# A change to a kernel

A Trainium2 kernel in Tile for eight cores. Each change is traced through the code before it is run; then its result is given, and at the end why.

## The inputs

From the reference program:

~~~python
kernel_name = 'mk_decoder_preln_d1_seqx_r8_a9c4f9'
~~~

The reference program's inputs, by name, type and shape, before any split over the cores:

~~~text
x: bfloat16 [32, 100, 256]
ctx_512: bfloat16 [32, 1444, 64]
L0_attn_Wq: bfloat16 [256, 256]
L0_attn_bq: bfloat16 [256]
L0_attn_Wk: bfloat16 [256, 256]
L0_attn_bk: bfloat16 [256]
L0_attn_Wv: bfloat16 [256, 256]
L0_attn_bv: bfloat16 [256]
L0_attn_Wg: bfloat16 [256, 256]
L0_attn_bg: bfloat16 [256]
L0_attn_Wo: bfloat16 [256, 256]
L0_attn_bo: bfloat16 [256]
L0_attn_gn_w: bfloat16 [256]
L0_attn_gn_b: bfloat16 [256]
L0_attn_decay: bfloat16 [16]
L0_xattn_Wq: bfloat16 [2048, 256]
L0_xattn_w_kc_q: bfloat16 [16, 128, 192]
L0_xattn_w_kc_kv: bfloat16 [16, 128, 64]
L0_xattn_W_qr: bfloat16 [16, 192, 64]
L0_xattn_W_kr: bfloat16 [16, 64, 64]
L0_xattn_Wo: bfloat16 [256, 2048]
L0_ffn_w1: bfloat16 [704, 256]
L0_ffn_w2: bfloat16 [704, 256]
L0_ffn_w3: bfloat16 [256, 704]
~~~

## The kernel

This version passes the check below. Lines that stand in the diff are not repeated here, as marked.

~~~python
import numpy as np
import ml_dtypes
import concourse.bass as bass
import concourse.tile as tile
from concourse import mybir
BF = mybir.dt.bfloat16
F32 = mybir.dt.float32
ALU = mybir.AluOpType
AF = mybir.ActivationFunctionType
AX = mybir.AxisListType
N_CORES = 8
B, S, E, H, HD = 4, 100, 256, 16, 16
K, DQ, R, DC, L = 128, 192, 64, 64, 1444
# ... lines 14 to 20 stand in the diff
    ax = ("core_a", "core_b", "hbm")
    return {
        "x": (ax, None, None),
        "ctx_512": (ax, None, None),
        "L0_xattn_Wo": (None, ax),
        "L0_xattn_w_kc_kv": (ax, None, None),
        "L0_ffn_w1": (ax, None),
        "L0_ffn_w2": (ax, None),
        "L0_ffn_w3": (None, ax),
    }
def _rope_tables(length, dim):
    inv = (1.0 / 10000.0 ** (np.arange(0, dim, 2, dtype=np.float32) / np.float32(dim))).astype(np.float32)
    f = np.arange(length, dtype=np.float32)[:, None] * inv[None, :]
    return np.repeat(np.sin(f), 2, axis=-1), np.repeat(np.cos(f), 2, axis=-1)
def _bf(a):
    return np.ascontiguousarray(a).astype(ml_dtypes.bfloat16)
# ... lines 37 to 45 stand in the diff
    cq = cos[:, q]
    sq = np.where((q < 96)[None], sin[:, far], -sin[:, far])
    qt = np.stack([cq, sq], 0).transpose(2, 0, 3, 1)
    sin, cos = _rope_tables(L, DC)
    sg = np.concatenate([-sin[:, :32], sin[:, 32:]], -1)
    kt = np.zeros((128, 2, LT, DC), np.float32)
    for n, t in enumerate((cos, sg)):
        kt[:, n, :LMAIN] = t[: 128 * LMAIN].reshape(128, LMAIN, DC)
        kt[:LTAIL, n, LMAIN] = t[128 * LMAIN:]
    c["c2"] = _bf(np.concatenate([qt.reshape(128, -1), kt.reshape(128, -1)], 1))
    return c
def kernel(tc, ins, outs):
    nc = tc.nc
    V, G, A, T, SY = nc.vector, nc.gpsimd, nc.scalar, nc.tensor, nc.sync
    out = outs[0]
    consts = {k: nc.inline_tensor(v, name="tab_" + k) for k, v in _constants().items()}
    import contextlib
    st = contextlib.ExitStack()
    with st:
        wp = st.enter_context(tc.sbuf_pool(name="wp", bufs=1))
        wk = st.enter_context(tc.sbuf_pool(name="wk", bufs=2))
        w1p = st.enter_context(tc.sbuf_pool(name="w1p", bufs=1))
        ms = st.enter_context(tc.psum_pool(name="ms", bufs=2))
        sc = st.enter_context(tc.psum_pool(name="sc", bufs=2))
        avp = st.enter_context(tc.psum_pool(name="avp", bufs=1))
        rot = [0]
        spread = [True]
        def psum(shape, dt=F32):
            n = int(np.prod(shape[1:]))
            rot[0] += 1
            if spread[0] and rot[0] % 2:
                t = sc.tile([128, 1024 if dt == F32 else 2048], dt, name="s", tag="s")
            else:
                t = ms.tile([128, 512 if dt == F32 else 1024], dt, name="mt", tag="mt")
            ap = t[0:shape[0], 0:n]
            if len(shape) == 3:
                ap = ap.rearrange("p (a b) -> p a b", a=shape[1])
            return ap
        def nat(key, t, sl):
# ... lines 85 to 126 stand in the diff
        SY.dma_start(out=wkv[:], in_=ins["L0_xattn_w_kc_kv"][:, :, :].rearrange("h k d -> k h d"))
        w12n = wp.tile([FP, 2, E], BF, name="w12n")
        SY.dma_start(out=w12n[:, 0, :], in_=ins["L0_ffn_w1"][:, :])
# ... lines 130 to 174 stand in the diff
            V.bn_aggr(out=mv[:], in_=stt[:])
# ... lines 176 to 182 stand in the diff
                T.transpose(p[:, k, :], src[:, k * 128:(k + 1) * 128], ident[0:S, 0:S])
            evac(eng, dst[:], p)
        wa = wp.tile([128, 2, 8, 3, 128], BF, name="wa", tag="t12")
        def prep_a():
            for g in range(8):
                ps = [psum([128, 2, DQ]) for _ in range(2)]
                for k in range(2):
                    for s_ in range(2):
                        for t in range(2):
                            T.matmul(ps[t][:, k, :], wxq[64 * t:64 * t + 64, g, s_, k * 128:(k + 1) * 128],
# ... lines 193 to 198 stand in the diff
            G.memset(wqb[0:64, :, :, :, 64:128].bitcast(F32), 0.0)
            G.memset(wqb[64:128, :, :, :, 0:64].bitcast(F32), 0.0)
            for t in range(2):
                o = 64 * t
# ... lines 203 to 216 stand in the diff
                for k in range(2):
                    T.transpose(p[:, t, k * 128:(k + 1) * 128], wxo[:, k, t * 128:(t + 1) * 128], ident)
            woT = wp.tile([128, 2, E], BF, name="woT")
            V.tensor_copy(out=woT[:], in_=p)
            p = psum([128, E])
            for t in range(2):
                T.matmul(p[64 * t:64 * t + 64, :], wkv[:, t, :], woT[:, t, :], start=True, stop=True)
            V.tensor_copy(out=pay[:, PM:PM + E], in_=p)
            p = psum([128, 4, FP], BF)
            for n in range(2):
                for k in range(2):
                    T.transpose(p[:, 2 * n + k, :], w12n[:, n, k * 128:(k + 1) * 128], ident[0:FP, 0:FP])
            V.tensor_copy(out=pay[:, P1:P1 + 4 * FP], in_=p.rearrange("p a b -> p (a b)"))
            p = psum([FP, 2, 128], BF)
            for k in range(2):
                T.transpose(p[:, k, :], w3n[:, k, :], ident)
            V.tensor_copy(out=pay[0:FP, P3:P3 + E], in_=p.rearrange("p a b -> p (a b)"))
# ... lines 234 to 239 stand in the diff
        def prep_ffn():
            gs = wp.tile([128, 3], F32, name="gs")
            V.tensor_reduce(out=gs[:], in_=gat[:, :, PS:PS + 6].bitcast(F32).rearrange("p r n -> p n r"), axis=AX.X, op=ALU.add)
            p = psum([128, 3])
            T.matmul(p, onesf[:], gs[:], start=True, stop=True)
            thr = wp.tile([128, 2, 3], F32, name="thr")
            V.tensor_scalar(out=thr[:, 0, :], in0=p, scalar1=1.0 / (FH * E), scalar2=FFN_EPS, op0=ALU.mult, op1=ALU.add)
            V.tensor_scalar(out=thr[:, 1, :], in0=thr[:, 0, :], scalar1=-0.5, scalar2=None, op0=ALU.mult)
            V.tensor_scalar(out=thr[:, 0, :], in0=thr[:, 0, :], scalar1=0.5, scalar2=None, op0=ALU.mult)
            for n, (o, w, np_) in enumerate(((P1, 176, 128), (P2, 176, 128), (P3, 256, FP))):
                src = gat[0:np_, :, o:o + w]
# ... lines 251 to 270 stand in the diff
                for c in range(4):
                    for k in range(2):
# ... lines 273 to 289 stand in the diff
            for i in range(4):
                pr = psum([S, 4, S])
                for c in range(4):
                    T.matmul(pr[:, c, :], qk[32 * i:32 * i + 32, 1, c, :], qk[32 * i:32 * i + 32, 0, c, :], start=True, stop=True)
                V.tensor_tensor(out=rd[:, 4 * i:4 * i + 4, :], in0=pr, in1=dmat[:, 4 * i:4 * i + 4, :], op=ALU.mult)
            pa = psum([S, H, HD + 1])
            for h in range(H):
# ... lines 297 to 305 stand in the diff
            V.tensor_tensor(out=sm[:, 3, :], in0=a[:, :, HD], in1=a[:, :, HD], op=ALU.mult)
            V.tensor_scalar(out=sm[:, 3, :], in0=sm[:, 3, :], scalar1=1.0, scalar2=LN_EPS, op0=ALU.max, op1=ALU.mult)
# ... lines 308 to 332 stand in the diff
            for m in range(6):
                p = psum([128, 4, S])
                for j in range(4):
                    g, c = divmod(4 * m + j, 3)
                    for k in range(2):
                        T.matmul(p[:, j, :], wa[:, k, g, c, :], xnT[:, k, :], start=(k == 0), stop=(k == 1))
                src = p
                if eng is A:
                    qb = wk.tile([128, 4, S], BF, name="qb")
                    A.copy(out=qb[:], in_=p)
                    src = qb[:]
                o = m % 3
                for u in range(2):
                    V.tensor_tensor(out=uv[:, u, 4 * m:4 * m + 4, :], in0=src, in1=qtab[:, u, o:o + 4, :], op=ALU.mult)
            qr = wk.tile([128, 2, 4, S], BF, name="qr")
            for m in range(2):
                p = psum([128, 4, S])
                for j in range(4):
                    g = 4 * m + j
                    for u in range(2):
                        for c in range(3):
                            T.matmul(p[:, j, :], wqb[:, u, g, c, :], uv[:, u, 3 * g + c, :], start=(u == 0 and c == 0), stop=(u == 1 and c == 2))
                evac(eng, qr[:, m], p)
            for m in range(2):
# ... lines 357 to 368 stand in the diff
            eng.tensor_tensor(out=t1[:], in0=ctn[:, b], in1=ktab[:, 0], op=ALU.mult)
            eng.tensor_tensor(out=t2[:, :, 0:32], in0=ctn[:, b, :, 32:64], in1=ktab[:, 1, :, 0:32], op=ALU.mult)
            eng.tensor_tensor(out=t2[:, :, 32:64], in0=ctn[:, b, :, 0:32], in1=ktab[:, 1, :, 32:64], op=ALU.mult)
            kd = w1p.tile([128, LT, 2, DC], BF, name="kd")
            eng.tensor_tensor(out=kd[:, :, 0, :], in0=t1[:], in1=t2[:], op=ALU.add)
            eng.tensor_copy(out=kd[:, :, 1, :], in_=kd[:, :, 0, :])
            eng.tensor_copy(out=kvr[:, b, :, 0:DC], in_=kd[:, :, 0, :])
            for g in range(2):
                p = psum([128, 6, 128], BF)
                for c in range(6):
# ... lines 379 to 434 stand in the diff
            V.tensor_tensor(out=x2[:, b, :], in0=po, in1=x1[:, b, :], op=ALU.add)
# ... lines 436 to 442 stand in the diff
            for hf in range(2):
                ps = []
                for w in range(2):
                    p = psum([FP, 4, S])
                    for c in range(4):
                        for k in range(2):
                            o = w * 176 + k * FP
                            T.matmul(p[:, c, :], tq[:, 4 * hf + c, o:o + FP], xnT[:, k, :], start=(k == 0), stop=(k == 1))
                    ps.append(p)
                th = wk.tile([FP, 4, S], F32, name="fth")
                A.activation(out=th[:], in_=ps[0], func=AF.Tanh, scale=-0.5)
                V.scalar_tensor_tensor(out=hid[:, 4 * hf:4 * hf + 4, :], in0=th[:], scalar=1.0, in1=ps[1], op0=ALU.add, op1=ALU.mult)
            po = psum([S, E])
# ... lines 456 to 479 stand in the diff
        ffn(0, V)
        cns[2] = attention(2)
# ... lines 482 to 489 stand in the diff
        ev2 = [wp.tile([S, 2, N_CORES, E], BF, name="ev%d" % i, tag=("t8", "t12")[i]) for i in range(2)]
        ev = [ev2[b // 2][:, b % 2] for b in range(B)]
        ov = out[:, :, :].rearrange("(r b) s e -> s r b e", b=B)
        with tc.collective(replica_groups=[list(range(8))], shared_outs=[e[:] for e in ev2], sems=B) as cc:
            for b in range(B):
                cc.remote_dma_broadcast_einops(ev[b], ys[b][:], remote_sem=cc.sems[b], repeat="R p f -> S p R f")
            for b in range(B):
                cc.wait_inc(cc.sems[b], 16, acquire=[ev[b]])
                SY.dma_start(out=ov[:, :, b, :], in_=ev[b])
~~~

## The check

Each version is built for the chip and then run in the instruction-level simulator with its race detector on. The run must end, and the outputs must be finite and agree with the reference within bounds. A version can fail by a data race, a semaphore race, a deadlock, NaN or inf, wrong values, a read of memory that it has not written, or a refusal by the build. The simulator fills memory that was never written with NaN and refuses most reads of bytes that still belong to an earlier tile. Tile gives a tile its slot at its first write; tiles of one tag take their slots in the order in which the code first writes them, while other ready work may be reordered; a deadlock over slots is found when the kernel is built.

## Change 1, to the kernel above

~~~diff
--- before.py
+++ after.py
@@ -14,7 +14,7 @@
 FH, FC, FP = 704, 8, 88
 LT, LMAIN, LTAIL = 12, 11, 36
 PM, P1, P2, P3, PS, PW = 0, 256, 432, 608, 864, 872
-NCH = 13
+NCH = 14
 LN_EPS = 1e-5
 FFN_EPS = 1e-8
 def input_shard_spec():
@@ -37,9 +37,11 @@
 def _constants():
     c = {}
     d = np.arange(S)[None, :] - np.arange(S)[:, None]
+    sel = np.zeros((128, 2 * S), np.float32)
+    sel[0, :S], sel[0, S:] = 1.0, 2.0
     dm = np.zeros((128, 2 * S), np.float32)
     dm[:S] = np.stack([np.maximum(d, 0), (d >= 0).astype(np.float32)], 1).reshape(S, 2 * S)
-    c["c1"] = _bf(np.concatenate([np.eye(128, dtype=np.float32), dm], 1))
+    c["c1"] = _bf(np.concatenate([np.eye(128, dtype=np.float32), dm, sel], 1))
     sin, cos = _rope_tables(S, DQ)
     q = 3 * (np.arange(128)[:, None] % 64) + np.arange(6)[None, :] % 3
     far = (q + 96) % DQ
@@ -85,42 +87,45 @@
             SY.dma_start(out=t[sl] if sl is not None else t[:], in_=ins["L0_attn_" + key][:, :].rearrange("(k p) n -> p k n", p=128))
         xt = wp.tile([S, B, E], BF, name="xt")
         SY.dma_start(out=xt[:, 0, :], in_=ins["x"][0])
-        c1 = wp.tile([128, 128 + 2 * S], BF, name="c1")
+        c1 = wp.tile([128, 128 + 4 * S], BF, name="c1")
         A.dma_start(out=c1[:], in_=consts["c1"][:, :])
         wqn = wp.tile([128, 2, E], BF, name="wqn")
         wkn = wp.tile([128, 2, E], BF, name="wkn")
+        brow = wp.tile([128, 7, E], BF, name="brow")
+        dec = wp.tile([S, H], BF, name="dec")
+        wvg = wp.tile([128, 2, 2 * E], BF, name="wvg")
         nat("Wq", wqn, None)
         A.dma_start(out=wkn[:], in_=ins["L0_attn_Wk"][:, :].rearrange("(k p) n -> p k n", p=128))
-        brow = wp.tile([128, 7, E], BF, name="brow")
-        dec = wp.tile([S, H], BF, name="dec")
-        G.dma_start(out=dec[:], in_=ins["L0_attn_decay"][None, :].to_broadcast([S, H]))
-        for n, key in enumerate(("bq", "bk", "bv", "bg", "bo", "gn_w", "gn_b")):
-            (A if n < 2 else G).dma_start(out=brow[:, n, :], in_=ins["L0_attn_" + key][None, :].to_broadcast([128, E]))
-        wvg = wp.tile([128, 2, 2 * E], BF, name="wvg")
         nat("Wv", wvg, (slice(None), slice(None), slice(0, E)))
         nat("Wg", wvg, (slice(None), slice(None), slice(E, 2 * E)))
-        wkq = wp.tile([128, 8, 2, DQ], BF, name="wkq")
-        SY.dma_start(out=wkq[:], in_=ins["L0_xattn_w_kc_q"][:, :, :].rearrange("(g t) (p s) q -> (t p) g (s q)", t=2, s=2))
+        for n, key in enumerate(("bq", "bk", "bv", "bg", "bo", "gn_w", "gn_b")):
+            if n == 2:
+                A.dma_start(out=dec[:], in_=ins["L0_attn_decay"][None, :].to_broadcast([S, H]))
+            A.dma_start(out=brow[:, n, :], in_=ins["L0_attn_" + key][None, :].to_broadcast([128, E]))
+        wkq = wp.tile([128, 8, 2, DQ], BF, name="wkq", tag="t6")
         wxq = wp.tile([128, 8, 2, E], BF, name="wxq", tag="t8")
+        wkqv = ins["L0_xattn_w_kc_q"][:, :, :].rearrange("(g t) (p s) q -> (t p) g (s q)", t=2, s=2)
         wxqv = ins["L0_xattn_Wq"][:, :].rearrange("(g p s) n -> p g (s n)", g=8, s=2)
         for hh in range(2):
+            SY.dma_start(out=wkq[:, 4 * hh:4 * hh + 4].rearrange("p g s n -> p g (s n)"), in_=wkqv[:, 4 * hh:4 * hh + 4])
             SY.dma_start(out=wxq[:, 4 * hh:4 * hh + 4].rearrange("p g s n -> p g (s n)"), in_=wxqv[:, 4 * hh:4 * hh + 4])
         won = wp.tile([128, 2, E], BF, name="won")
         nat("Wo", won, None)
         wqc = wp.tile([128, 8, 3, 64], BF, name="wqc")
         SY.dma_start(out=wqc[:].rearrange("p g t r -> p g (t r)"), in_=ins["L0_xattn_W_qr"][:, :, :].rearrange("(g t) (p s) r -> (t p) g (s r)", t=2, s=3))
+        ctn = wp.tile([128, B, LT, DC], BF, name="ctn")
+        V.memset(ctn[:, :, LMAIN, :], 0.0)
         c2 = wp.tile([128, 12 * S + 2 * LT * DC], BF, name="c2")
         SY.dma_start(out=c2[:], in_=consts["c2"][:, :])
+        SY.dma_start(out=ctn[:, 0:1, 0:LMAIN, :], in_=ins["ctx_512"][0:1, 0:128 * LMAIN, :].rearrange("b (p c) d -> p b c d", p=128))
+        SY.dma_start(out=ctn[0:LTAIL, :, LMAIN, :], in_=ins["ctx_512"][:, 128 * LMAIN:, :].rearrange("b p d -> p b d"))
         wkrn = wp.tile([128, 8, 128], BF, name="wkrn")
-        G.memset(wkrn[:].bitcast(F32), 0.0)
+        V.memset(wkrn[:].bitcast(F32), 0.0)
         wkr = ins["L0_xattn_W_kr"][:, :, :].rearrange("(p t) d r -> t d p r", t=2)
         SY.dma_start(out=wkrn[0:64, :, 0:64], in_=wkr[0])
         SY.dma_start(out=wkrn[64:128, :, 64:128], in_=wkr[1])
-        ctn = wp.tile([128, B, LT, DC], BF, name="ctn")
-        G.memset(ctn[:, :, LMAIN, :], 0.0)
-        SY.dma_start(out=ctn[:, 0:1, 0:LMAIN, :], in_=ins["ctx_512"][0:1, 0:128 * LMAIN, :].rearrange("b (p c) d -> p b c d", p=128))
-        SY.dma_start(out=ctn[0:LTAIL, :, LMAIN, :], in_=ins["ctx_512"][:, 128 * LMAIN:, :].rearrange("b p d -> p b d"))
         SY.dma_start(out=xt[:, 1:, :], in_=ins["x"][1:].rearrange("b s e -> s b e"))
+        SY.dma_start(out=ctn[:, 1:, 0:LMAIN, :], in_=ins["ctx_512"][1:, 0:128 * LMAIN, :].rearrange("b (p c) d -> p b c d", p=128))
         wxo = wp.tile([128, 2, 256], BF, name="wxo")
         SY.dma_start(out=wxo[:], in_=ins["L0_xattn_Wo"][:, :].rearrange("(k p) n -> p k n", p=128))
         wkv = wp.tile([128, 2, DC], BF, name="wkv")
@@ -130,45 +135,51 @@
         SY.dma_start(out=w12n[:, 1, :], in_=ins["L0_ffn_w2"][:, :])
         w3n = wp.tile([128, 2, FP], BF, name="w3n")
         SY.dma_start(out=w3n[:], in_=ins["L0_ffn_w3"][:, :].rearrange("(k p) n -> p k n", p=128))
-        SY.dma_start(out=ctn[:, 1:, 0:LMAIN, :], in_=ins["ctx_512"][1:, 0:128 * LMAIN, :].rearrange("b (p c) d -> p b c d", p=128))
         ident = c1[:, 0:128]
-        dtab = c1[0:S, 128:].rearrange("p (a b) -> p a b", a=2)
+        dtab = c1[0:S, 128:128 + 2 * S].rearrange("p (a b) -> p a b", a=2)
+        sel1 = c1[:, 128 + 2 * S:128 + 3 * S]
+        sel2 = c1[:, 128 + 3 * S:128 + 4 * S]
         qtab = c2[:, 0:12 * S].rearrange("p (u c s) -> p u c s", u=2, c=6)
         ktab = c2[:, 12 * S:].rearrange("p (u c d) -> p u c d", u=2, c=LT)
         mhalf = wp.tile([128, H], F32, name="mhalf")
         G.memset(mhalf[:], -0.5)
         onesf = wp.tile([128, 128], F32, name="onesf")
-        G.memset(onesf[:], 1.0)
+        x1 = wp.tile([S, B, E], F32, name="x1")
+        v1 = [wp.tile([S, H, HD + 1], BF, name="v1_%d" % b) for b in range(B)]
+        V.memset(v1[0][:, :, HD:], 1.0)
+        qz = [wp.tile([128, 2, 8, S], BF, name="qz%d" % b) for b in range(B)]
         wpad = wp.tile([128, 2, 2, 16, 32], BF, name="wpad")
-        V.memset(wpad[:].bitcast(F32), 0.0)
-        bpad = wp.tile([128, 2, 16, 32], BF, name="bpad")
-        V.memset(bpad[:].bitcast(F32), 0.0)
-        for n, w in enumerate((wqn, wkn)):
-            wv_ = w[:].rearrange("p k (h d) -> p k h d", d=16)
-            bv_ = brow[:, n, :].rearrange("p (h d) -> p h d", d=16)
-            scl = 0.25 if n == 0 else 1.0
-            V.tensor_scalar(out=wpad[:, n, :, :, 0:16], in0=wv_, scalar1=scl, scalar2=None, op0=ALU.mult)
-            V.tensor_scalar(out=bpad[:, n, :, 0:16], in0=bv_, scalar1=scl, scalar2=None, op0=ALU.mult)
-        bt = psum([128, 8, 128], BF)
-        for n in range(2):
-            for c in range(4):
-                T.transpose(bt[:, n * 4 + c, :], bpad[:, n, 4 * c:4 * c + 4, :].rearrange("p h d -> p (h d)"), ident)
+        bpad = wp.tile([128, 2, 16, 32], BF, name="bpad", tag="t2")
         bcol = wp.tile([128, 8], F32, name="bcol")
-        V.tensor_copy(out=bcol[:], in_=bt[:, :, 0])
         dmat = wp.tile([S, H, S], BF, name="dmat")
         darg = wp.tile([S, H, S], F32, name="darg", tag="t10")
-        decv = dec[:].rearrange("p (c i) -> p i c", c=4)
-        for i in range(4):
-            G.tensor_tensor(out=darg[:, 4 * i:4 * i + 4], in0=dtab[:, 0:1, :].to_broadcast([S, 4, S]),
-                            in1=decv[:, i, :].unsqueeze(2).to_broadcast([S, 4, S]), op=ALU.mult)
-        A.activation(out=dmat[:], in_=darg[:], func=AF.Exp)
-        V.tensor_tensor(out=dmat[:], in0=dmat[:], in1=dtab[:, 1:2, :].to_broadcast([S, H, S]), op=ALU.mult)
+        def prep_r():
+            V.memset(wpad[:].bitcast(F32), 0.0)
+            V.memset(bpad[:].bitcast(F32), 0.0)
+            for n, w in enumerate((wqn, wkn)):
+                wv_ = w[:].rearrange("p k (h d) -> p k h d", d=16)
+                bv_ = brow[:, n, :].rearrange("p (h d) -> p h d", d=16)
+                scl = 0.25 if n == 0 else 1.0
+                V.tensor_scalar(out=wpad[:, n, :, :, 0:16], in0=wv_, scalar1=scl, scalar2=None, op0=ALU.mult)
+                V.tensor_scalar(out=bpad[:, n, :, 0:16], in0=bv_, scalar1=scl, scalar2=None, op0=ALU.mult)
+            bt = psum([128, 8, 128], BF)
+            for n in range(2):
+                for c in range(4):
+                    T.transpose(bt[:, n * 4 + c, :], bpad[:, n, 4 * c:4 * c + 4, :].rearrange("p h d -> p (h d)"), ident)
+            V.tensor_copy(out=bcol[:], in_=bt[:, :, 0])
+        def prep_d():
+            decv = dec[:].rearrange("p (c i) -> p i c", c=4)
+            for i in range(4):
+                V.tensor_tensor(out=darg[:, 4 * i:4 * i + 4], in0=dtab[:, 0:1, :].to_broadcast([S, 4, S]),
+                                in1=decv[:, i, :].unsqueeze(2).to_broadcast([S, 4, S]), op=ALU.mult)
+            A.activation(out=dmat[:], in_=darg[:], func=AF.Exp)
+            V.tensor_tensor(out=dmat[:], in0=dmat[:], in1=dtab[:, 1:2, :].to_broadcast([S, H, S]), op=ALU.mult)
         def evac(eng, out, in_):
             if eng is A:
                 A.copy(out=out, in_=in_)
             else:
                 eng.tensor_copy(out=out, in_=in_)
-        def layernorm(src, dst):
+        def layernorm(src, dst, eng=None):
             stt = wk.tile([S, 6], F32, name="st6")
             V.bn_stats(out=stt[:], in_=src)
             mv = wk.tile([S, 2], F32, name="mv")
@@ -176,7 +187,7 @@
             rs = wk.tile([S, 2], F32, name="rs")
             V.tensor_scalar(out=rs[:, 0:1], in0=mv[:, 1:2], scalar1=LN_EPS, scalar2=None, op0=ALU.add)
             G.tensor_tensor(out=rs[:, 1:2], in0=rs[:, 0:1], in1=mhalf[0:S, 0:1], op=ALU.pow)
-            V.tensor_scalar(out=dst, in0=src, scalar1=mv[:, 0:1], scalar2=rs[:, 1:2], op0=ALU.subtract, op1=ALU.mult)
+            (eng or V).tensor_scalar(out=dst, in0=src, scalar1=mv[:, 0:1], scalar2=rs[:, 1:2], op0=ALU.subtract, op1=ALU.mult)
         def transpose_tok(src, dst, eng):
             p = psum([128, 2, S], BF)
             for k in range(2):
@@ -193,6 +204,15 @@
                                      wkq[64 * t:64 * t + 64, g, s_, :], start=(s_ == 0), stop=(s_ == 1))
                 for t in range(2):
                     A.copy(out=wa[:, :, g, :, 64 * t:64 * t + 64], in_=ps[t].rearrange("p k (q s) -> p k s q", s=3))
+        def rsqrt(y, v, tmp):
+            I32 = mybir.dt.int32
+            V.tensor_scalar(out=tmp.bitcast(I32), in0=v.bitcast(I32), scalar1=1, scalar2=None, op0=ALU.logical_shift_right)
+            V.tensor_scalar(out=y.bitcast(I32), in0=tmp.bitcast(I32), scalar1=-1, scalar2=0x5f3759df, op0=ALU.mult, op1=ALU.add)
+            V.tensor_scalar(out=v, in0=v, scalar1=-0.5, scalar2=None, op0=ALU.mult)
+            for _ in range(2):
+                V.tensor_tensor(out=tmp, in0=y, in1=y, op=ALU.mult)
+                V.tensor_tensor(out=tmp, in0=tmp, in1=v, op=ALU.mult)
+                V.scalar_tensor_tensor(out=y, in0=tmp, scalar=1.5, in1=y, op0=ALU.add, op1=ALU.mult)
         wkrT = wp.tile([128, 8, 128], BF, name="wkrT")
         wqb = wp.tile([128, 2, 8, 3, 128], BF, name="wqb")
         def prep_q():
@@ -203,14 +223,14 @@
                 V.tensor_copy(out=wqb[o:o + 64, 0, :, :, o:o + 64], in_=wqc[o:o + 64])
                 for hf in range(2):
                     d0, s0 = o + 32 * hf, o + 32 * (1 - hf)
-                    V.tensor_copy(out=wqb[d0:d0 + 32, 1, :, :, o:o + 64], in_=wqc[s0:s0 + 32])
+                    G.tensor_copy(out=wqb[d0:d0 + 32, 1, :, :, o:o + 64], in_=wqc[s0:s0 + 32])
             p = psum([128, 8, 128], BF)
             for i in range(8):
                 T.transpose(p[:, i, :], wkrn[:, i, :], ident)
             V.tensor_copy(out=wkrT[:], in_=p)
         gat = wp.tile([128, 8, PW], BF, name="gat")
         def prep_shared():
-            pay = wp.tile([128, PW], BF, name="pay")
+            pay = wp.tile([128, PW], BF, name="pay", tag="t2")
             G.memset(pay[:].bitcast(F32), 0.0)
             p = psum([128, 2, E], BF)
             for t in range(2):
@@ -234,6 +254,7 @@
             psf = pay[:, PS:PS + 6].bitcast(F32)
             V.tensor_reduce(out=psf[0:FP, 0:2], in_=w12n[:], axis=AX.X, op=ALU.add, apply_absolute_value=True)
             V.tensor_reduce(out=psf[:, 2:3], in_=w3n[:].rearrange("p c n -> p (c n)"), axis=AX.X, op=ALU.add, apply_absolute_value=True)
+            G.memset(onesf[:], 1.0)
             with tc.collective(replica_groups=[list(range(8))], shared_outs=[gat[:]], sems=1) as cc:
                 cc.remote_dma_broadcast_einops(gat[:].bitcast(mybir.dt.int32), pay[:].bitcast(mybir.dt.int32), remote_sem=cc.sems[0], repeat="R p f -> S p R f")
                 cc.wait_inc(cc.sems[0], 16, acquire=[gat[:]])
@@ -251,20 +272,14 @@
                 dst = tq[0:np_, :, o - P1:o - P1 + w]
                 V.tensor_scalar(out=dst, in0=src, scalar1=thr[0:np_, 0, n:n + 1], scalar2=None, op0=ALU.is_gt)
                 V.tensor_scalar(out=src, in0=src, scalar1=thr[0:np_, 1, n:n + 1], scalar2=None, op0=ALU.is_lt)
-                G.tensor_tensor(out=dst, in0=src, in1=dst, op=ALU.subtract)
+                for r in range(0, 8, 2):
+                    G.tensor_tensor(out=dst[:, r:r + 2], in0=src[:, r:r + 2], in1=dst[:, r:r + 2], op=ALU.subtract)
         tq = wp.tile([128, 8, PS - P1], BF, name="tq", tag="t10")
-        x1 = wp.tile([S, B, E], F32, name="x1")
-        x2 = x1
-        v1 = [wp.tile([S, H, HD + 1], BF, name="v1_%d" % b) for b in range(B)]
-        for b in range(B):
-            G.memset(v1[b][:, :, HD:], 1.0)
-        qpT = wp.tile([128, 8, B * S], BF, name="qpT")
-        def retention(b, eng):
+        def retention_a(b, eng):
             xn = wk.tile([S, E], BF, name="xn")
-            layernorm(xt[:, b, :], xn[:])
+            layernorm(xt[:, b, :], xn[:], G if b else V)
             xnT = wk.tile([128, 2, S], BF, name="xnT")
             transpose_tok(xn, xnT, eng)
-            G.tensor_tensor(out=x1[:, b, :], in0=xt[:, b, :], in1=brow[0:S, 4, :], op=ALU.add)
             qk = wk.tile([128, 2, 4, S], BF, name="qk")
             for t in range(2):
                 p = psum([128, 4, S])
@@ -273,17 +288,16 @@
                         T.matmul(p[:, c, :], wpad[:, t, k, 4 * c:4 * c + 4, :].rearrange("p h d -> p (h d)"), xnT[:, k, :], start=(k == 0), stop=(k == 1))
                 V.tensor_tensor(out=qk[:, t], in0=p, in1=bcol[:, t * 4:t * 4 + 4].unsqueeze(2).to_broadcast([128, 4, S]), op=ALU.add)
             p = psum([S, 2, E])
+            pf = p.rearrange("p a b -> p (a b)")
             for k in range(2):
-                T.matmul(p.rearrange("p a b -> p (a b)"), xnT[:, k, :], wvg[:, k, :], start=(k == 0), stop=(k == 1))
-            V.tensor_tensor(out=v1[b][:, :, 0:HD], in0=p[:, 0, :].rearrange("p (h d) -> p h d", d=HD),
-                            in1=brow[0:S, 2, :].rearrange("p (h d) -> p h d", d=HD), op=ALU.add)
-            z = w1p.tile([S, E], F32, name="z")
-            V.tensor_tensor(out=z[:], in0=p[:, 1, :], in1=brow[0:S, 3, :], op=ALU.add)
+                T.matmul(pf, xnT[:, k, :], wvg[:, k, :], start=(k == 0), stop=False)
+            T.matmul(pf, sel1, brow[:, 2:4, :].rearrange("p a b -> p (a b)"), start=False, stop=True)
+            evac(eng, v1[b][:, :, 0:HD], p[:, 0, :].rearrange("p (h d) -> p h d", d=HD))
             th = w1p.tile([S, E], F32, name="th")
-            A.activation(out=th[:], in_=z[:], func=AF.Tanh, scale=0.5)
-            sl = w1p.tile([S, E], F32, name="sl")
-            V.scalar_tensor_tensor(out=sl[:], in0=th[:], scalar=1.0, in1=z[:], op0=ALU.add, op1=ALU.mult)
-            gwb = w1p.tile([S, 2, E], F32, name="gwb")
+            A.activation(out=th[:], in_=p[:, 1, :], func=AF.Tanh, scale=0.5)
+            sl = w1p.tile([S, E], BF, name="sl")
+            V.scalar_tensor_tensor(out=sl[:], in0=th[:], scalar=1.0, in1=p[:, 1, :], op0=ALU.add, op1=ALU.mult)
+            gwb = w1p.tile([S, 2, E], BF, name="gwb")
             for u in range(2):
                 G.tensor_tensor(out=gwb[:, u, :], in0=sl[:], in1=brow[0:S, 5 + u, :], op=ALU.mult)
             rd = wk.tile([S, H, S], BF, name="rd")
@@ -297,9 +311,12 @@
                 c, i = divmod(h, 4)
                 T.matmul(pa[:, h, :], rd[:, 4 * i + c, :], v1[b][:, h, :], start=True, stop=True)
             a = w1p.tile([S, H, HD + 1], F32, name="a")
-            V.tensor_copy(out=a[:], in_=pa)
+            evac(eng, a[:], pa)
+            return a, gwb
+        def retention_b(b, eng, a, gwb):
             av = a[:, :, 0:HD]
-            sm = wk.tile([S, 6, H], F32, name="sm")
+            sm = wk.tile([S, 8, H], F32, name="sm")
+            rsb = wk.tile([S, H], BF, name="rsb")
             sq = w1p.tile([S, H, HD], F32, name="sq")
             G.tensor_tensor(out=sq[:], in0=av, in1=av, op=ALU.mult)
             V.tensor_reduce(out=sm[:, 0, :], in_=av, axis=AX.X, op=ALU.add)
@@ -308,25 +325,27 @@
             V.tensor_scalar(out=sm[:, 0, :], in0=sm[:, 0, :], scalar1=1.0 / HD, scalar2=None, op0=ALU.mult)
             V.tensor_tensor(out=sm[:, 2, :], in0=sm[:, 0, :], in1=sm[:, 0, :], op=ALU.mult)
             V.tensor_tensor(out=sm[:, 3, :], in0=sm[:, 3, :], in1=sm[:, 2, :], op=ALU.subtract)
+            t1 = w1p.tile([S, H, HD], BF, name="t1")
+            t1f = t1[:].rearrange("p h d -> p (h d)")
+            V.tensor_tensor(out=t1[:], in0=av, in1=sm[:, 0, :].unsqueeze(2).to_broadcast([S, H, HD]), op=ALU.subtract)
             V.tensor_reduce(out=sm[:, 1, :], in_=sq[:], axis=AX.X, op=ALU.add)
             V.scalar_tensor_tensor(out=sm[:, 4, :], in0=sm[:, 1, :], scalar=1.0 / HD, in1=sm[:, 3, :], op0=ALU.mult, op1=ALU.add)
-            G.tensor_tensor(out=sm[:, 5, :], in0=sm[:, 4, :], in1=mhalf[0:S, :], op=ALU.pow)
-            t1 = w1p.tile([S, H, HD], F32, name="t1")
-            t1f = t1[:].rearrange("p h d -> p (h d)")
-            V.tensor_tensor(out=t1[:], in0=av, in1=sm[:, 0, :].unsqueeze(2).to_broadcast([S, H, HD]), op=ALU.subtract)
+            rsqrt(sm[:, 5, :], sm[:, 4, :], sm[:, 6, :])
+            V.tensor_copy(out=rsb[:], in_=sm[:, 5, :])
             V.tensor_tensor(out=t1f, in0=t1f, in1=gwb[:, 0, :], op=ALU.mult)
-            V.tensor_tensor(out=t1[:], in0=t1[:], in1=sm[:, 5, :].unsqueeze(2).to_broadcast([S, H, HD]), op=ALU.mult)
+            V.tensor_tensor(out=t1[:], in0=t1[:], in1=rsb[:].unsqueeze(2).to_broadcast([S, H, HD]), op=ALU.mult)
             gg = wk.tile([S, E], BF, name="gg")
             V.tensor_tensor(out=gg[:], in0=t1f, in1=gwb[:, 1, :], op=ALU.add)
             ggT = wk.tile([128, 2, S], BF, name="ggT")
             transpose_tok(gg, ggT, eng)
             po = psum([S, E])
             for k in range(2):
-                T.matmul(po, ggT[:, k, :], won[:, k, :], start=(k == 0), stop=(k == 1))
-            V.scalar_tensor_tensor(out=x1[:, b, :], in0=po, scalar=0.5, in1=x1[:, b, :], op0=ALU.mult, op1=ALU.add)
+                T.matmul(po, ggT[:, k, :], won[:, k, :], start=(k == 0), stop=False)
+            T.matmul(po, sel2, brow[:, 4, :], start=False, stop=True)
+            V.scalar_tensor_tensor(out=x1[:, b, :], in0=po, scalar=0.5, in1=xt[:, b, :], op0=ALU.mult, op1=ALU.add)
         def queries(b, eng):
             xn = wk.tile([S, E], BF, name="xn")
-            layernorm(x1[:, b, :], xn[:])
+            layernorm(x1[:, b, :], xn[:], G if b else V)
             xnT = wk.tile([128, 2, S], BF, name="xnT")
             transpose_tok(xn, xnT, eng)
             uv = w1p.tile([128, 2, 24, S], BF, name="uv")
@@ -357,12 +376,20 @@
                 p = psum([128, 4, S])
                 for j in range(4):
                     T.matmul(p[:, j, :], wkrT[:, 4 * m + j, :], qr[:, m, j, :], start=True, stop=True)
-                evac(V, qpT[:, 4 * m:4 * m + 4, b * S:(b + 1) * S], p)
+                for t in range(2):
+                    h = slice(64 * t, 64 * t + 64)
+                    evac(eng if t else V, qz[b][h, t, 4 * m:4 * m + 4, :], p[h])
         kvr = wp.tile([128, B, LT, DC + 1], BF, name="kvr")
-        G.memset(kvr[:, :, 0:LMAIN, DC:], 1.0)
-        G.memset(kvr[:, :, LMAIN, DC:], 0.0)
-        G.memset(kvr[0:LTAIL, :, LMAIN, DC:], 1.0)
         kvT = wp.tile([128, B, LT, 128], BF, name="kvT")
+        def prep_k():
+            for b in range(B):
+                for t in range(2):
+                    G.memset(qz[b][64 * (1 - t):64 * (1 - t) + 64, t].bitcast(F32), 0.0)
+            G.memset(kvr[:, :, 0:LMAIN, DC:], 1.0)
+            G.memset(kvr[:, :, LMAIN, DC:], 0.0)
+            G.memset(kvr[0:LTAIL, :, LMAIN, DC:], 1.0)
+            for b in range(1, B):
+                G.memset(v1[b][:, :, HD:], 1.0)
         def context(b, eng):
             t1 = w1p.tile([128, LT, DC], BF, name="kt1")
             t2 = w1p.tile([128, LT, DC], BF, name="kt2")
@@ -379,56 +406,53 @@
                     T.transpose(p[:, c, :], kd[:, g * 6 + c].rearrange("p a d -> p (a d)"), ident)
                 V.tensor_copy(out=kvT[:, b, 6 * g:6 * g + 6, :], in_=p)
         NP = 3
-        pts = [wp.tile([128, NCH * 128], BF, name="pt%d" % i) for i in range(NP)]
-        for t in pts:
-            G.memset(t[:, H * S:], 1.0)
+        pts = [wp.tile([128, 2, 800], BF, name="pt%d" % i) for i in range(NP)]
+        zc = wp.tile([128, B, NCH], F32, name="zc")
+        zb = wp.tile([128, B, NCH], F32, name="zb")
         pcount = [0]
+        def normalise(b, av):
+            zr = wk.tile([128, NCH], F32, name="zr")
+            cn = wk.tile([128, NCH, DC], BF, name="cn")
+            for bk in range(2):
+                a3 = av[:, bk, 0:455].rearrange("p (j d) -> p j d", d=65)
+                j = slice(7 * bk, 7 * bk + 7)
+                V.tensor_copy(out=zc[:, b, j], in_=a3[:, :, 64])
+                V.reciprocal(out=zr[:, j], in_=zc[:, b, j])
+                V.tensor_tensor(out=cn[:, j, :], in0=a3[:, :, 0:64], in1=zr[:, j].unsqueeze(2).to_broadcast([128, 7, DC]), op=ALU.mult)
+            return cn
         def attention(b):
             av = avp.tile([128, 2, 512], F32, name="av")
             pend = []
             def flush(lt, pt):
                 for j in range(NCH):
                     bk, o = divmod(j, 7)
-                    T.matmul(av[:, bk, o * 65:o * 65 + 65], pt[:, j * 128:(j + 1) * 128], kvr[:, b, lt, :],
+                    c = min(128 * (j // 2), 672)
+                    T.matmul(av[:, bk, o * 65:o * 65 + 65], pt[:, j % 2, c:c + 128], kvr[:, b, lt, :],
                              start=(lt == 0 and o == 0), stop=(lt == LT - 1), skip_group_check=True)
             for lt in range(LT):
                 pt = pts[pcount[0] % NP]
                 pcount[0] += 1
-                ptv = pt[:, 0:H * S].rearrange("p (t f n) -> p t f n", t=2, f=2)
+                ptv = pt[:].rearrange("p t (f n) -> p t f n", f=2)
                 for hf in range(2):
                     s = sc.tile([128, 1024], F32, name="s", tag="s")
                     for t in range(2):
-                        T.matmul(s[:, 512 * t:512 * t + 400], kvT[64 * t:64 * t + 64, b, lt, :],
-                                 qpT[64 * t:64 * t + 64, 4 * hf:4 * hf + 4, b * S:(b + 1) * S], start=True, stop=True)
+                        T.matmul(s[:, 512 * t:512 * t + 400], kvT[:, b, lt, :], qz[b][:, t, 4 * hf:4 * hf + 4, :], start=True, stop=True)
                     A.activation(out=ptv[:, :, hf, :], in_=s[:].rearrange("p (t n) -> p t n", t=2)[:, :, 0:400], func=AF.Exp)
                 pend.append((lt, pt))
                 if len(pend) > 1:
                     flush(*pend.pop(0))
             while pend:
                 flush(*pend.pop(0))
-            zr = wk.tile([128, NCH], F32, name="zr")
-            cn = wk.tile([128, NCH, DC], BF, name="cn")
-            for bk, n in ((0, 7), (1, 6)):
-                a3 = av[:, bk, 0:n * 65].rearrange("p (j d) -> p j d", d=65)
-                V.reciprocal(out=zr[:, 7 * bk:7 * bk + n], in_=a3[:, :, 64])
-                V.tensor_tensor(out=cn[:, 7 * bk:7 * bk + n, :], in0=a3[:, :, 0:64],
-                                in1=zr[:, 7 * bk:7 * bk + n].unsqueeze(2).to_broadcast([128, n, DC]), op=ALU.mult)
-            return cn
+            return normalise(b, av)
+        x2 = wp.tile([S, B, E], F32, name="x2", tag="t6")
         def project(b, cn, eng):
             ct = w1p.tile([128, 8, S], BF, name="ct")
-            pa = psum([64, 8, 128], BF)
-            for j in range(8):
-                T.transpose(pa[:, j, :], cn[:, j, :], ident)
-            pb = psum([64, 5, 128], BF)
-            for j in range(5):
-                T.transpose(pb[:, j, :], cn[:, 8 + j, :], ident)
-            fa = pa.rearrange("p a b -> p (a b)")
-            fb = pb.rearrange("p a b -> p (a b)")
-            ce = ct[0:64].rearrange("p a b -> p (a b)")
-            co = ct[64:128].rearrange("p a b -> p (a b)")
-            evac(eng, ce, fa[:, 0:800])
-            evac(V, co[:, 0:224], fa[:, 800:1024])
-            evac(V, co[:, 224:800], fb[:, 0:576])
+            p = psum([128, 7, 128], BF)
+            for i in range(7):
+                T.transpose(p[:, i, :], cn[:, 2 * i:2 * i + 2, :].rearrange("p a d -> p (a d)"), ident)
+            cf = ct[:].rearrange("p a b -> p (a b)")
+            evac(V, cf[:, 0:768], p[:, 0:6, :].rearrange("p a b -> p (a b)"))
+            evac(eng, cf[:, 768:800], p[:, 6, 96:128])
             po = psum([S, E])
             for p in range(8):
                 T.matmul(po, ct[:, p, :], gat[:, p, PM:PM + E], start=(p == 0), stop=(p == 7))
@@ -436,7 +460,7 @@
         ys = [wp.tile([S, E], BF, name="y%d" % b) for b in range(B)]
         def ffn(b, eng):
             xn = wk.tile([S, E], BF, name="xn")
-            layernorm(x2[:, b, :], xn[:])
+            layernorm(x2[:, b, :], xn[:], G if b < 3 else V)
             xnT = wk.tile([128, 2, S], BF, name="xnT")
             transpose_tok(xn, xnT, eng)
             hid = wk.tile([FP, FC, S], BF, name="hid")
@@ -456,24 +480,29 @@
             for c in range(FC):
                 T.matmul(po, hid[:, c, :], tq[0:FP, c, P3 - P1:P3 - P1 + E], start=(c == 0), stop=(c == FC - 1))
             V.scalar_tensor_tensor(out=ys[b][:], in0=po, scalar=0.5, in1=x2[:, b, :], op0=ALU.mult, op1=ALU.add)
-        retention(0, A)
+        prep_r()
+        prep_d()
+        r0 = retention_a(0, A)
         prep_a()
+        retention_b(0, A, *r0)
         prep_q()
+        prep_k()
         context(0, V)
         queries(0, A)
-        retention(1, A)
+        r1 = retention_a(1, V)
         spread[0] = False
         cns = {}
+        retention_b(1, V, *r1)
         queries(1, V)
         context(1, G)
-        retention(2, V)
         cns[0] = attention(0)
         prep_shared()
+        retention_b(2, V, *retention_a(2, V))
         queries(2, V)
         context(2, G)
-        retention(3, V)
         prep_ffn()
         cns[1] = attention(1)
+        retention_b(3, V, *retention_a(3, V))
         project(0, cns[0], V)
         queries(3, V)
         context(3, G)
@@ -482,8 +511,8 @@
         project(1, cns[1], V)
         ffn(1, V)
         project(2, cns[2], V)
+        ffn(2, V)
         cns[3] = attention(3)
-        ffn(2, V)
         spread[0] = True
         project(3, cns[3], A)
         ffn(3, A)
~~~

### Trace

1. The hunks, in order.
- NCH 13→14. `c1` gains `sel` (4S columns in all).
- Loads: `brow` and `dec` move to the A queue. `wkq` takes tag t6 and is loaded in halves. `ctn` and `wkrn` are zeroed on V.
- `prep_r` and `prep_d` become functions; `bpad` takes tag t2, `qz` is new, `v1[0]` is set on V.
- `layernorm` gains an engine, and `rsqrt` is new. In `prep_q` two copies move to G. `pay` takes t2, and `onesf` is set later.
- Retention splits into a and b: bias by matmul, and bf16 `sl`, `gwb`, `t1`.
- Queries fill `qz`; `prep_k`; `pts` becomes [128,2,800]; `zc`, `zb`, `normalise`; `x2` on t6; seven transposes in `project`; a new call order.

2. Tag t2 (bufs=1): could `pay` overwrite a live `bpad`? `bpad` is 2·16·32·2 = 2048 B, last read by the eight transposes in `prep_r`. `pay` is 1744 B, first written by `G.memset(pay...)` in `prep_shared`, much later. No read of `bpad` follows, so the slot passes on cleanly.

3. Tag t6: `wkq` is 8·2·192·2 = 6144 B, last read in `prep_a`; `x2` is 4096 B, first written in `project(0)`. Tag t10 holds `darg` (read only in `prep_d`), then `tq` (written in `prep_ffn`). Each earlier tile's last read is issued before the next tile's first write, and none of those reads needs the later tile: no cycle.

4. Space, in bytes per partition.
- wp inputs and constants: xt 2048, c1 1056, wqn+wkn 2048, brow 3584, dec 32, wvg 2048, t6 6144, t8 8192, won 1024, wqc 3072, ctn 6144, c2 5472, wkrn 2048, wxo 1024, wkv 256, w12n 1024, w3n 352, mhalf 64, onesf 512 = 46144.
- wp rest: x1 4096, v1 2176, qz 12800, wpad 4096, t2 2048, bcol 32, dmat 3200, t10 9728, t12 12288, wkrT 2048, wqb 12288, gat 13952, kvr 6240, kvT 12288, pts 9600, zc+zb 448, ys 2048, woT 1024, gs+thr 64 = 110464.
- wk twice: st6, mv, rs 96; qb 800, qr 1600, xn 512, xnT 400, qk 1600, rd 3200, sm 512, rsb 32, gg 512, ggT 400, zr 64, cn 1792, hid 1600, fth 1600 = 14720, doubled 29440.
- w1p: uv 9600, th 1024, sl 512, gwb 1024, a 1088, sq 1024, t1 512, kt1+kt2 3072, kd 3072, ct 1600 = 22528.
- Total 208576. The Trainium skill's SBUF page gives about 208 KiB usable = 212992. About 4.4 KB remain, and rounding to 32 B adds only a few hundred bytes at most. It fits.

5. Bias by matmul: `sel[0, :S], sel[0, S:] = 1.0, 2.0`, other rows zero. `T.matmul(pf, sel1, brow[:, 2:4, :]...)` has K=128, M=100, N=512: one bank. It adds row 0 of bv and bg once. The load writes all 128 partitions of `brow`, so zero times garbage does not arise. The group has start only at k=0 and stop at the last. `sel2` gives 2·bo, and `scalar=0.5` gives bo, added to `xt`: the old residual. Only one input of the `sl` instruction is PSUM.

6. `rsqrt`: is integer arithmetic on an fp32 ALU fatal? The shift is raw bits. `scalar1=-1, scalar2=0x5f3759df` runs in fp32: near 1.6e9 the rounding is about 64 units of the last mantissa place, a relative change near 1e-5 in a first guess that is itself off by some 3%. Two Newton steps, `y*(1.5 - 0.5*v*y*y)`, bring it near 5e-6. `v` is scaled by -0.5 only after its bits are read, and the buffers sm 4, 5, 6 are distinct. Row 7 of `sm` is never read. The rounding of `rsb`, `t1` and `gwb` to bf16 is of the size of `gg`'s own.

7. `G.tensor_copy(out=wqb[d0:d0 + 32, 1, ...], in_=wqc[s0:s0 + 32])` shifts 32 partitions on GpSimd. With o=0, hf=0: out 0–31, in 32–63; the starts are multiples of 32. The skill says that core k owns 16 partitions, but does not say whether a shifted operand is refused. The memsets cover the other 64 columns, so they do not overlap these copies; the `wqc` load is a DMA that Tile orders. This stays an open risk, without a printed line that makes it fail.

8. `qz`: is every byte written before scores read it? `evac(..., qz[b][h, t, 4 * m:4 * m + 4, :], p[h])` fills half t for m=0,1. `prep_k` zeroes partitions 64–127 for t=0 and 0–63 for t=1, all four b, before `queries(0)`. Both halves are covered. `kd` is copied to two halves, so `kvT[:, b, lt, :]` with K=128 gives k·q_t plus zero. The output is 400 columns at 0 and 512, one bank each.

9. Attention by trips. The two activations write `pt` columns 0–399 and 400–799 for both t, so the dropped memset is not needed. In `flush`: j=0 takes t=0, c=0; j=7 takes t=1, c=384, bank 1, start at o=0; j=13 takes t=1, c=min(768,672)=672, ending at 800. Each bank has 7·65=455 columns, and its first matmul at lt=0 starts it; the others overwrite their cleared columns.

10. `project`: transpose i turns `cn[:, 2i:2i+2]` into partitions t·64+d. Seven of 128 bf16 columns are 1792 B, within a bank. Chunks 0–5 give 0–767; chunk 6 begins at 672, so 96:128 gives 768–799. The columns match `ct` as eight heads of S.

11. Tiles across calls: `a` and `gwb` (bufs=1) live from `retention_a` to `retention_b`; no second `retention_a` lies between, for 0 (only `prep_a`) or 1. `cn` has two slots: attention(2) follows project(0), attention(3) follows project(1). PSUM is 2+4+2 = 8 banks. `prep_a` holds two tiles while `spread` is True, one from each pool; later `ffn(0)`, `ffn(1)` and `ffn(2)` hold two of tag mt and then release them. No wait cycle appears.

12. Moved initial writes: `v1[0]` on V before `retention_a(0)`; `v1[1..3]` in `prep_k` before `retention_a(1)`; the `kvr` ones before attention; `onesf` in `prep_shared`, read in `prep_ffn`; `ctn` memset before its tail load. `layernorm` on G reads `xt`, `x1`, `x2`, all SBUF. `zb` is neither written nor read, so no NaN can come from it.

13. Weighing: the riskiest new access is the 128-row read of `qz`, closed by the `prep_k` memset together with both `evac` halves. What is left is builder taste on the shifted G copy, the int32 immediates and the unused `zb`, and about 4 KB of spare space. The forecast is that it passes.

Verdict before the run: it passes the check (chance of passing: 82 in 100).

### Result

The version passed the check.

## Why change 1 passed

A near version read memory that it had not written, or went out of bounds:

~~~text
concourse.bass_interp.WorkerFailure: Worker process crashed during simulation: 1 (exit code 1), 2 (exit code 1), 3 (exit code 1), 4 (exit code 1), 5 (exit code 1), 6 (exit code 1), 7 (exit code 1), 8 (exit code 1)
Worker 1 raised RuntimeError: Attempt to read data for sbuf tensor dmat_180 (id: 38) accessed memory that's uninitialized
(The other workers' errors are in this exception's `raised`, and on stderr.)
~~~

From that version to this one:

~~~diff
--- before.py
+++ after.py
@@ -482,6 +482,6 @@
             V.scalar_tensor_tensor(out=ys[b][:], in0=po, scalar=0.5, in1=x2[:, b, :], op0=ALU.mult, op1=ALU.add)
         prep_r()
+        prep_d()
         r0 = retention_a(0, A)
-        prep_d()
         prep_a()
         retention_b(0, A, *r0)
~~~

The place that breaks most easily is the new pair of functions: `dmat` and `darg` are now filled only when `prep_d()` is called. `retention_a` reads `dmat` in `V.tensor_tensor(out=rd[:, 4 * i:4 * i + 4, :], in0=pr, in1=dmat[:, 4 * i:4 * i + 4, :], op=ALU.mult)`. In this version the calls run `prep_r()`, `prep_d()`, `r0 = retention_a(0, A)`, so the `AF.Exp` activation and the mask multiply on `dmat` are traced before that read, and Tile orders the read after them.

The near version called `prep_d()` after `retention_a(0, A)`. Its message names `dmat_180` as read while uninitialized. At that read no write to `dmat` had yet been traced, so there was nothing to order the read behind; the later writes could only be placed after it. Tile's dependencies follow the order in which the code issues accesses. That rule comes from the code and from how Tile tracks accesses; the message confirms its result.

The other moved writes also precede their reads: `prep_r` fills `wpad` and `bcol` first, `V.memset(v1[0][:, :, HD:], 1.0)` stands before the calls, and `prep_k()` precedes `queries(0, A)`, `attention(0)` and `retention_a(1, V)`.

The trace in hindsight. The forecast was right. The deciding check should have been `dmat`, the buffer of the near version's message; no step set its write in `prep_d` against its read in `retention_a`. Step 3 touches only `darg`, and step 12's list of moved initial writes leaves out `dmat`, `wpad` and `bcol`. Steps 8, 9 and 12 did close `qz`, `pts`, `v1`, `kvr` and `onesf` correctly.

Step 1 miscounts: the `G.tensor_copy` line in `prep_q` stands inside the loops over `t` and `hf`, so four copies move to G, not two, and `c1` is 128 + 4S columns wide, not 4S. Neither slip bears on the result. The recounted space total is 46144 + 110464 + 29440 + 22528 = 208576 B against about 208 KiB.

The pass settles step 7's doubt about the shifted GpSimd copy and step 13's about integer immediates and space, for the build and simulator only; a chip was not run. Step 6's error estimates were not measured.

To carry over. When inline setup code becomes functions called later, list each buffer the function fills and check that its call stands before the first call that reads the buffer; Tile orders a read only behind writes already issued.
